# A change to a kernel

A Trainium2 kernel in raw Bass for eight cores. Each change is traced through the code before it is run; then its result is given, and at the end why.

## The inputs

From the reference program:

~~~python
kernel_name = 'mk_seq_preln_d1_jaxref_1024_35d2e1'
def setup_inputs(seed: int = 0):
    np.random.seed(seed)
    _w = jnp.asarray
    def _L0_attn_setup():
        import jax, jax.numpy as jnp
        import numpy as np
        EMBED = 1024
        N_HEAD = 16
        HEAD_DIM = EMBED // N_HEAD
        key = jax.random.key(seed)
        ks = jax.random.split(key, 9)
        def xavier(k, shape, fan_in, fan_out):
            bound = float(np.sqrt(6.0 / (fan_in + fan_out)))
            return jax.random.uniform(k, shape, jnp.float32, -bound, bound)
        x = jax.random.normal(ks[0], (4, 2048, EMBED), jnp.float32)
        wq = xavier(ks[1], (N_HEAD, EMBED, HEAD_DIM), EMBED, HEAD_DIM)
        wk = xavier(ks[2], (N_HEAD, EMBED, HEAD_DIM), EMBED, HEAD_DIM)
        wv = xavier(ks[3], (N_HEAD, EMBED, HEAD_DIM), EMBED, HEAD_DIM)
        bq = jnp.zeros((N_HEAD, 1, HEAD_DIM), jnp.float32)
        bk = jnp.zeros((N_HEAD, 1, HEAD_DIM), jnp.float32)
        bv = jnp.zeros((N_HEAD, 1, HEAD_DIM), jnp.float32)
        bnd = 1.0 / float(np.sqrt(EMBED))
        wo = jax.random.uniform(ks[4], (EMBED, EMBED), jnp.float32, -bnd, bnd)
        bo = jax.random.uniform(ks[5], (EMBED,), jnp.float32, -bnd, bnd)
        return {'x': x, 'wq': wq, 'bq': bq, 'wk': wk, 'bk': bk, 'wv': wv, 'bv': bv, 'wo': wo, 'bo': bo}
    _L0_attn_in = _L0_attn_setup()
    def _L0_ffn_setup():
        import jax, jax.numpy as jnp
        import numpy as np
        D_IN, D_HID = (1024, 4096)
        def _ternary(key, shape):
            return jax.random.randint(key, shape, -1, 2).astype(jnp.float32)
        def _tlin(x, w, s):
            return jnp.einsum('bsi,oi->bso', x, w) * s
        key = jax.random.key(seed)
        ks = jax.random.split(key, 12)
        inv = lambda fan: 1.0 / np.sqrt(fan).astype(np.float32)
        return {'x': jax.random.normal(ks[0], (4, 2048, D_IN), dtype=jnp.float32), 'w1_w': _ternary(ks[1], (D_HID, D_IN)), 'w1_s': jax.random.uniform(ks[2], (D_HID,), dtype=jnp.float32) * inv(D_IN), 'w2_w': _ternary(ks[3], (D_HID, D_IN)), 'w2_s': jax.random.uniform(ks[4], (D_HID,), dtype=jnp.float32) * inv(D_IN), 'h1_w': _ternary(ks[5], (D_HID, D_HID)), 'h1_s': jax.random.uniform(ks[6], (D_HID,), dtype=jnp.float32) * inv(D_HID), 'h2_w': _ternary(ks[7], (D_HID, D_HID)), 'h2_s': jax.random.uniform(ks[8], (D_HID,), dtype=jnp.float32) * inv(D_HID), 'w3_w': _ternary(ks[9], (D_IN, D_HID)), 'w3_s': jax.random.uniform(ks[10], (D_IN,), dtype=jnp.float32) * inv(D_HID)}
    _L0_ffn_in = _L0_ffn_setup()
    _d = {
        "L0_attn_x": _L0_attn_in["x"],
        "L0_attn_wq": _L0_attn_in["wq"],
        "L0_attn_bq": _L0_attn_in["bq"],
        "L0_attn_wk": _L0_attn_in["wk"],
        "L0_attn_bk": _L0_attn_in["bk"],
        "L0_attn_wv": _L0_attn_in["wv"],
        "L0_attn_bv": _L0_attn_in["bv"],
        "L0_attn_wo": _L0_attn_in["wo"],
        "L0_attn_bo": _L0_attn_in["bo"],
        "L0_ffn_w1_w": _L0_ffn_in["w1_w"],
        "L0_ffn_w1_s": _L0_ffn_in["w1_s"],
        "L0_ffn_w2_w": _L0_ffn_in["w2_w"],
        "L0_ffn_w2_s": _L0_ffn_in["w2_s"],
        "L0_ffn_h1_w": _L0_ffn_in["h1_w"],
        "L0_ffn_h1_s": _L0_ffn_in["h1_s"],
        "L0_ffn_h2_w": _L0_ffn_in["h2_w"],
        "L0_ffn_h2_s": _L0_ffn_in["h2_s"],
        "L0_ffn_w3_w": _L0_ffn_in["w3_w"],
        "L0_ffn_w3_s": _L0_ffn_in["w3_s"],
    }
    _x0 = _d["L0_attn_x"]
    _d["L0_attn_x"] = jax.random.normal(jax.random.fold_in(jax.random.key(seed), 1), (8, 2048, 1024), dtype=_x0.dtype)
    del _x0
    return _d
~~~

## The kernel

This version passes the check below. Parts that the changes do not touch are left out, as marked.

~~~python
import itertools
import numpy as np
from contextlib import ExitStack
import concourse.bass as bass
import concourse.mybir as mybir
from concourse.bass_utils import run_bass_kernel_spmd
F32 = mybir.dt.float32
BF16 = mybir.dt.bfloat16
AF = mybir.ActivationFunctionType
ALU = mybir.AluOpType
AX = mybir.AxisListType
B, S, D, H, E, HID = 8, 2048, 1024, 16, 64, 4096
KD = D // 128
# ... lines 14 to 32 left out
def side_items():
# ... lines 34 to 46 left out
    window(OSTART, OSTART + 56, *[("o", m) for m in range(KD)], ("l", 0), ("l", 1))
    return out
def rounds_of(item):
    return 1 if item[0] in ("nk", "nq") else KD
GROUPS = tuple((a, a + 2) for a in range(0, TC, 2))
LANDS = (7, 9, 11, 13, 16, 18.5, 21, 23, 25.5, 28, 33, 36, 38.5, 41, 43.5, 46, 37)
def input_order():
    jobs, users, left, came = {}, {}, {}, {}
    def job(name, eng, us, after, prio, lag):
        jobs[name] = (eng, us, prio, lag)
        left[name] = len(after)
        came[name] = 0.0
        for a in after:
            users.setdefault(a, []).append(name)
    for c in range(TC):
        g = [i for i, (a, b) in enumerate(GROUPS) if a <= c < b][0]
        job(("x", c), "in", 0.0, [], 0, 0.0)
        job(("bn", c), "DVE", 1.6, [("x", c)], (2, c), 0.1)
        job(("nz", c), "ACT", 1.19, [("nw", g)] + ([("tr", c - 4)] if c >= 4 else []), (1, c), 0.1)
        job(("tr", c), "PE", 0.55, [("nz", c)] + ([("kt", c - 2)] if c >= 2 else []), (0, c), 0.2)
        job(("kt", c), "ACT", 0.97, [("tr", c)], (1, c), 0.1)
        job(("v", c), "PE", 1.74, [("kt", c), ("wv", 0)] + ([("kv", c - 2)] if c >= 2 else []), (3, c), 0.2)
        job(("kv", c), "DVE", 0.7, [("v", c)], (3, c), 0.1)
    job(("wv", 0), "in", 0.0, [], 0, 0.0)
    for g, (a, b) in enumerate(GROUPS):
        job(("ve", g), "DVE", 0.2, [("bn", b - 1)], (1, g), 0.1)
        job(("rw", g), "ACT", 0.5, [("ve", g)], (0, g), 0.1)
        job(("nw", g), "DVE", 1.35, [("rw", g)], (0, g), 0.1)
    for x, (w, blk) in enumerate((("k", 0), ("q", 0), ("k", 1), ("q", 1), ("k", 2), ("k", 3))):
        after = [("kt", 4 * blk + 3)] + ([("kq", x - 1 if x == 5 else x - 2)] if x >= 2 else [])
        job(("qk", x), "PE", 1.74, after, (2 if x < 5 else 0, x), 0.2)
        job(("kq", x), "ACT", 0.7, [("qk", x)], (2 if x < 5 else 0, x), 0.1)
    for x, need in enumerate((("kq", 3), ("kq", 3), ("kq", 5))):
        job(("sq", x), "DVE", 0.75, [need] + ([("nm", 0)] if x == 2 else []), (2, 20 + x) if x < 2 else (0, 20), 0.1)
        job(("nm", x), "PE", 0.43, [("sq", x)] + ([("fm", x - 1)] if x else [("kq", 4)]), (1, x), 0.2)
        job(("fm", x), "DVE", 1.5, [("nm", x)], (2, 30 + x) if x < 2 else (0, 30), 0.1)
    soon = [(LANDS[n[1]] if n[0] == "x" else LANDS[TC] if n[0] == "wv" else 0.0, n) for n in jobs if not left[n]]
    ready = {"PE": [], "ACT": [], "DVE": []}
# ... lines 85 to 89 left out
    while ("fm", 2) not in begun:
        for t, n in sorted(y for y in soon if y[0] <= now + 1e-9):
            soon.remove((t, n))
            if jobs[n][0] == "in":
# ... lines 94 to 97 left out
                continue
            ready[jobs[n][0]].append(n)
        if any(t <= now + 1e-9 for t, n in soon):
            continue
# ... lines 102 to 120 left out
def pe_pick(ready, rank, val, now):
    best = None
    for n in ready:
        if n[0] == "S":
            return n
        if n[0] == "V":
            turn = n[2] != val["way"]
            if n[1] != val["next"][n[2]] or (turn and now < val["end"] + TURN - 1e-9):
                continue
# ... lines 130 to 136 left out
def timetable(side, norms, late_values):
# ... lines 138 to 140 left out
    def job(name, eng, us, after, prio, lag=None):
        after = [a for a in after if a is not None]
        eng_of[name], took[name], left[name], rank[name] = eng, us, len(after), prio
        late[name] = {"PE": 0.27, "ACT": 0.08, "DVE": 0.1, "SP": 2.3}[eng] if lag is None else lag
        users.setdefault(name, [])
        for a in after:
            users.setdefault(a, []).append(name)
    for c in late_values:
        job(("vs", c, 0), "PE", 1.75, [("vk", c - 2)] if c - 2 in late_values else [], (1, -50.0 + c))
        job(("vk", c), "DVE", 0.7, [("vs", c, 0)], (0, 0))
    for it in range(NS):
# ... lines 152 to 154 left out
        after = [("E", it - 2) if it >= 2 else None]
        if it % 32 == 0 and (j or h):
            after += [("F", at[("q", j, h)])] + ([("F", at[("k", j, 1)])] if j and not h else [])
        job(("S", it), "PE", 0.216, after, (0, 0))
        after = [("S", it)] + ([("V", it - NPB, 0), ("V", it - NPB, 1)] if it >= NPB else [])
        if it % 32 == 0:
            after += [("M", x) for x in (norms.index(("nq", j, h)), norms.index(("nk", j, 1))) if x >= 3]
        job(("E", it), "ACT", 1.1, after, (1, it))
        after = [("E", it)] + ([("C", I - 1)] if c == 0 and I else [])
        if I == 0 and c in late_values:
            after += [("vk", c)]
        if c == 0 and j == 4 and h == 0:
            after += [("F", at[("v", 7)])]
        for o in range(2):
            job(("V", it, o), "PE", 0.216, after, (1, it + VLAG))
        if c == TC - 1 and I < NB - 1:
            job(("C", I), "DVE", 1.4, [("V", it, 0), ("V", it, 1), ("D", I - 2) if I >= 2 else None], (0, 0))
            job(("DR", I), "SP", 1.1, [("C", I), ("RC", I - 1) if I else None], (0, it))
            job(("RC", I), "DVE", 0.25, [("DR", I)], (1, 0))
            job(("DB", I), "SP", 4.5, [("RC", I), ("D", I - 1) if I else None], (0, it), 4.0)
            job(("D", I), "DVE", 1.4, [("DB", I)], (2, 0))
    total, done = {}, {}
    for x, a, b in side:
        total[a] = total.get(a, 0) + 2 * rounds_of(x) + 6
    for x, (item, a, b) in enumerate(side):
        kind, nr = item[0], rounds_of(item)
        free = ("F", x - 1) if x else None
        want = done.get(a, 0)
        done[a] = want + 2 * nr + 6
        if kind == "l":
            job(("R", x, 0), "PE", 1.0, [free, ("ST", KD - 1)], (1, a))
            job(("F", x), "DVE", 2.2, [("R", x, 0)], (1, 0))
            job(("VA", item[1]), "DVE", 1.0, [("F", x)], (1, 0))
            continue
        for r in range(2 * nr):
            after = ([free] if x else [("vk", c) for c in late_values]) if r == 0 else [("R", x, r - 1)] if r == nr else []
            if kind in ("nk", "nq") and r == 0:
                after += [("Q", norms.index(item))]
            if kind == "o" and r == 0:
                after += [("D", 2 * (8 + NBOTH) - 1)]
            job(("R", x, r), "PE", 0.216, after, (1, a + (b - a) * (want + r + 3) / total[a]))
        last = [("R", x, 2 * nr - 1)]
        if kind in ("q", "k"):
            n = norms.index(("n" + kind,) + item[1:])
            job(("F", x), "DVE", 1.3, last, (1, 0))
            job(("Q", n), "DVE", 0.75, [("F", x)] + ([("R", at[norms[n - 2]], 1)] if n >= 5 else []), (2, 0))
        elif kind == "v":
            job(("F", x), "DVE", 1.4, last, (1, 0))
        elif kind in ("nq", "nk"):
            n = norms.index(item)
            job(("F", x), "DVE", 1.3, last, (1, 0))
# ... lines 206 to 220 stand in the diff
    gate = {n for n in eng_of if n[0] == "R" and n[2] > 0}
    held = set()
    came = {n: 0.0 for n in eng_of}
    soon = [(0.0, n) for n in eng_of if not left[n]]
    val = {"next": [0, 0], "way": 0, "end": -9.0}
    now, n_left, step = 0.0, len(eng_of), {"PE": -1, "ACT": 0}
    while n_left:
        for t, n in [y for y in soon if y[0] <= now + 1e-9]:
            soon.remove((t, n))
            if n in gate:
                held.add(n)
            else:
                ready[eng_of[n]].append(n)
        moved = False
        for e in engines:
            while ready[e] and busy[e] <= now + 1e-9:
                if e == "PE":
                    pick = pe_pick(ready[e], rank, val, now)
                    if pick is None:
                        break
                else:
                    pick = min(ready[e], key=lambda y: (rank[y][0], came[y] if rank[y][0] else 0, rank[y], str(y)))
                ready[e].remove(pick)
                if pick[0] == "S":
                    step["PE"] = pick[1]
                elif pick[0] == "E":
                    step["ACT"] = pick[1]
                else:
                    steps[e][step["PE" if e == "PE" else "ACT"]].append(pick)
                busy[e] = now + took[pick]
                if pick[0] == "V":
                    val["next"][pick[2]] = pick[1] + 1
                    val["way"], val["end"] = pick[2], busy[e]
                n_left -= 1
                moved = True
                for u in users[pick]:
                    left[u] -= 1
                    came[u] = max(came[u], now + took[pick] + late[pick])
                    if not left[u]:
                        soon.append((came[u], u))
                nxt = ("R", pick[1], pick[2] + 1) if pick[0] == "R" else None
                if nxt in gate:
                    gate.remove(nxt)
                    if nxt in held:
# ... lines 265 to 267 left out
        later += [busy[e] for e in engines if ready[e] and busy[e] > now + 1e-9]
        if ready["PE"] and busy["PE"] <= now + 1e-9:
# ... lines 270 to 275 left out
def build_nc():
    nc = bass.Bass("TRN2", target_bir_lowering=False)
    xst = nc.dram_tensor("xst", [128, KD * S], F32, kind="ExternalInput").ap()
# ... lines 279 to 287 left out
    w1_d = nc.dram_tensor("w1", [KH, 128, KD * 128], F32, kind="ExternalInput").ap()
    w2_d = nc.dram_tensor("w2", [KH, 128, KD * 128], F32, kind="ExternalInput").ap()
    h1_d = nc.dram_tensor("h1", [KH, 128, KH * 128], F32, kind="ExternalInput").ap()
    h2_d = nc.dram_tensor("h2", [KH, 128, KH * 128], F32, kind="ExternalInput").ap()
    w3_d = nc.dram_tensor("w3", [KD, 128, KH * 128], F32, kind="ExternalInput").ap()
# ... lines 293 to 296 left out
    s3_d = nc.dram_tensor("s3", [128, KD], F32, kind="ExternalInput").ap()
    out_fm = nc.dram_tensor("out_fm", [128, KD * S], F32, kind="ExternalOutput").ap()
    x2hbm = nc.dram_tensor("x2hbm", [128, KD * S], F32, kind="Internal").ap()
    xn1d = nc.dram_tensor("xn1d", [128, KD * THALF], BF16, kind="Internal").ap()
# ... lines 301 to 310 left out
    s3_sb = nc.alloc_sbuf_tensor("s3_sb", [128, KD], F32)[:]
# ... lines 312 to 333 left out
    lnacc = [at("lnacc0", 159744, 2048, F32), at("lnacc1", 147456, 2048, F32)]
    lnm = [at("lnm0", 81920, 1024, F32), at("lnm1", 159744, 1024, F32)]
    lnv = [at("lnv0", 86016, 1024, F32), at("lnv1", 163840, 1024, F32)]
    lntmp2 = [x[:, 0:1024] for x in lnacc]
    lntmp = [x[:, 1024:2048] for x in lnacc]
# ... lines 339 to 372 left out
    with es:
        s_v = es.enter_context(nc.semaphore("s_v"))
        def vop(v, meth, *a, **kw):
            v.wait_ge(s_v, n["v"])
            getattr(v, meth)(*a, **kw).then_inc(s_v, 1)
            n["v"] += 1
            return n["v"]
        units, blocks = UNITS, BLOCKS
        side = side_items()
        items = [x for x, a, b in side]
        idx_of = {it_: x for x, it_ in enumerate(items)}
        norms = [("nq", 0, 0), ("nk", 0, 0), ("nk", 0, 1)] + [x for x in items if x[0] in ("nq", "nk")]
        norm_no = {x: i for i, x in enumerate(norms)}
        pf_before = [sum(1 for y in items[:x] if y[0] != "o") for x in range(len(items) + 1)]
        first, late_values, late_evictions = input_order()
        steps = timetable(side, norms, late_values)
        rounds_until, seen = {}, {}
        for p in itertools.chain(*steps["PE"]):
            if p[0] == "V":
                seen[p[1]] = seen.get(p[1], 0) + 1
                rounds_until[p[1]] = sum(seen.values())
        wloads = [("k", 0, 2), ("q", 0, 0), ("k", 1, 3), ("q", 1, 1)]
        for j in range(2, 8):
            wloads += [("k", j, 2 + j % 2), ("q", j, j % 2)]
        wloads += [("q4", 5, 0), ("q4", 6, 3)]
        wbuf = {}
        wcnt = [0] * 4
        for w, j, b in wloads:
            wcnt[b] += 1
            wbuf[(w, j)] = (b, 16 * wcnt[b])
        def wkey(w, j, h):
            return ("q4", j) if w == "q" and h == 1 and NBOTH <= j <= 6 else (w, j)
        def last_user(w, j):
            us = [x for x, y in enumerate(items) if y[0] in ("q", "k") and wkey(*y) == (w, j)]
            return max(us) + 1 if us else 0
        def vbase(c, j):
            return (((j // 4) * TC + c) * 4 + j % 4) * 192
        def v_out(c, grp):
            o = vbase(c, 4 * grp)
            return v_sb[:, o:o + 768].rearrange("p (j t e) -> p j t e", t=3, e=64)[:, :, 0:3:2, :]
        def x2p(b, m):
            if b < 2:
                return x2a[b][:, m * 512:(m + 1) * 512]
            return x2b[2 * (b - 2) + m // 4][:, (m % 4) * 512:(m % 4 + 1) * 512]
        sem = {}
        for nm in ("x0", "x1", "x2", "x3", "x4", "x5", "x6", "x7", "bqk", "bv", "cst", "id", "on",
                   "wv0", "wv1", "wo", "wb0", "wb1", "wb2", "wb3", "vone", "bqs",
                   "bst", "bag", "ve", "lnl", "rt", "nw", "ap", "xt", "t", "te", "qp", "qe", "vp", "vev",
# ... lines 421 to 427 stand in the diff
        worder = [m for i in range(NP) for m in (i, i + NP)]
        stages = []
        free = [7, 8]
        cur = dict(zip(("B11", "B22", "T1", "T3", "T4", "T6", "T7"), range(7)))
        g0 = 0
        for hf in range(2):
            stages.append(("w12", hf, dict(cur), list(free), None, None))
            for lay in ("h1", "h2"):
                nxt = {"B11": free[0], "B22": free[1], "T1": cur["T1"], "T3": cur["T3"],
                       "T4": cur["T4"], "T6": cur["B22"], "T7": cur["B11"]}
                stages.append((lay, hf, dict(cur), list(free), nxt, g0))
                free = [cur["T6"], cur["T7"]]
                cur = nxt
                g0 += NP
            stages.append(("w3", hf, dict(cur), list(free), None, g0))
            g0 += NP3
        GH = 2 * NP + NP3
        xn = [mats[7], mats[stages[3][3][0]]]
        xr_o = [stages[3][3][1], stages[7][3][1]]
        lsrc = {"h1": h1_d, "h2": h2_d, "w3": w3_d}
        lsc = {"h1": sh1_sb, "h2": sh2_sb}
        psrc = []
        for lay, hf, ins_, fr, nxt, gb in stages:
            if lay in ("h1", "h2"):
                psrc += [(lay, i, i + NP) for i in range(NP)]
            elif lay == "w3":
                psrc += [(lay, i, i + NP3) for i in range(NP3)]
        SN = {"S5": 0, "S2": 1, "S1": 2, "S6": 3, "S7": 4}
        def ssum(name):
            return wsum[:, SN[name] * 2048:(SN[name] + 1) * 2048]
        def ablk(g, name):
            o = (g % 2) * 8192 + {"A11": 0, "A12": 1, "A21": 2, "A22": 3}[name] * 2048
            return raw[:, o:o + 2048]
        def wslot(idx):
            o = 8192 + 4096 + (idx % 4) * 1024
            return raw[:, o:o + 1024]
        def pt(p):
            o = (p % 2) * 1024
            return btile[:, o:o + 512], btile[:, o + 512:o + 1024]
        def bound(lay, hf):
            return None if lay is None else hf * 2 + (1 if lay == "h2" else 0)
        for nm in ("w1", "w2", "m5", "m2", "m3", "m4", "m1", "m6", "m7",
                   "silu", "y5", "b12", "b21", "b22", "b11",
                   "gate", "t12", "T", "s", "x1s", "ca", "c22", "cb", "c11",
# ... lines 472 to 476 left out
        with nc.psum_tensor("ps_f", [128, 4096], F32) as ps_f:
# ... lines 478 to 480 left out
            def half(c, which):
                o = (c % 2) * 2048 + which * 1024
                return ps_f[:, o:o + 1024]
            def pbank(b):
                return ps_f[:, b * 512:(b + 1) * 512]
            with nc.Block() as blk:
                def xres_load(g, x):
                    b, m = (x % 2, x // 2) if x < 16 else (2 + (x - 16) // 8, x % 8)
                    if x >= 4:
                        g.wait_ge(sem["x2e"], x - 3)
                    g.dma_start(xres[:, (x % 4) * 512:(x % 4 + 1) * 512],
                                xst[:, m * S + b * 512: m * S + (b + 1) * 512]
                                ).then_inc(sem["xr%d" % (x % 4)], 16)
                @blk.gpsimd
                def _(g):
                    def load_w(w, j):
                        b, val = wbuf[(w, j)]
                        src = (wk_d if w == "k" else wq_d)[:, j * 1024:(j + 1) * 1024]
                        g.dma_start(wqk[:, b * 1024:(b + 1) * 1024], src).then_inc(sem["wb%d" % b], 16)
                    def load_v(grp):
                        g.dma_start(wv_sb.rearrange("p (k n c) -> p k n c", n=2, c=512)[:, :, grp, :],
                                    wv_d.rearrange("p (k n c) -> p k n c", n=2, c=512)[:, :, grp, :]
                                    ).then_inc(sem["wv%d" % grp], 16)
                    g.dma_start(ident, ident_c).then_inc(sem["id"], 16)
                    load_w("k", 0)
                    load_w("q", 0)
                    g.dma_start(ones_bf, ones_c).then_inc(sem["on"], 16)
                    g.wait_ge(sem["xt"], 6)
                    load_v(0)
                    g.wait_ge(sem["xt"], 13)
                    load_w("k", 1)
                    load_w("q", 1)
                    load_v(1)
                    content = {b: (w, j) for w, j, b in wloads[:4]}
                    for w, j, b in wloads[4:]:
                        u = last_user(*content[b])
                        if u:
                            g.wait_ge(sem["pd"], u)
                        else:
                            g.wait_ge(sem["qp"], 6)
                        load_w(w, j)
                        content[b] = (w, j)
                        if j in (6, 7) and w != "q4":
                            g.wait_ge(sem["pd"], idx_of[("v", 7)] + 1)
                            g.wait_ge(sem["vp"], TC)
# ... lines 526 to 533 stand in the diff
                        if c >= 8:
                            sy.wait_ge(sem["xt"], c - 7)
                        sy.dma_start(xin(c), xtm_d[c]).then_inc(sem["x%d" % (c % 8)], 16)
                    load_x(0)
                    load_x(1)
                    sy.dma_start(bqs, bq_d).then_inc(sem["bqk"], 16)
                    sy.dma_start(bks, bk_d).then_inc(sem["bqk"], 16)
                    for c in range(2, 8):
                        load_x(c)
                    sy.dma_start(bvrep_sb, bv_d).then_inc(sem["bv"], 16)
                    for c in range(8, TC):
                        load_x(c)
                    for dst, src in ((ones_f, ones_c), (bo_sb, bo_d), (s1_sb, s1_d), (s2_sb, s2_d),
                                     (sh1_sb, sh1_d), (sh2_sb, sh2_d), (s3_sb, s3_d)):
                        sy.dma_start(dst, src).then_inc(sem["cst"], 16)
                    def den_rows(I):
                        sy.wait_ge(sem["ev"], 2 * (I + 1))
                        if I >= 1:
                            sy.wait_ge(sem["rc"], I)
                        sy.dma_start(den[:, 0:4], sE[I % 2][64:65, :]).then_inc(sem["da"], 16)
                        sy.dma_start(den[:, 4:8], sO[I % 2][0:1, :]).then_inc(sem["da"], 16)
                    def den_rep(I):
                        sy.wait_ge(sem["rc"], I + 1)
                        sy.dma_start(dend[2 * I], rden[:, 0:4]).then_inc(sem["db"], 16)
                        sy.dma_start(dend[2 * I + 1], rden[:, 4:8]).then_inc(sem["db"], 16)
                        sy.wait_ge(sem["db"], 32 * (I + 1))
                        if I >= 1:
                            sy.wait_ge(sem["ml"], 2 * I)
                        sy.dma_start(rb[0:64, :], dend[2 * I:2 * I + 1].partition_broadcast(64)
                                     ).then_inc(sem["dc"], 16)
                        sy.dma_start(rb[64:128, :], dend[2 * I + 1:2 * I + 2].partition_broadcast(64)
                                     ).then_inc(sem["dc"], 16)
                    def store_x2(m, b):
                        sy.wait_ge(sem["x2e"], 2 * m + b + 1)
                        sy.dma_start(x2hbm[:, m * S + b * 512: m * S + (b + 1) * 512],
                                     x2p(b, m)).then_inc(sem["st0"], 16)
                    for it in range(NS):
                        for kind, y in steps["SP"][it]:
                            if kind == "DR":
                                den_rows(y)
                            elif kind == "DB":
                                den_rep(y)
                            else:
                                store_x2(y // 2, y % 2)
                    den_rows(NB - 1)
                    den_rep(NB - 1)
                    for x in range(16):
                        b, m = 2 + x // 8, x % 8
                        sy.wait_ge(sem["x2e"], 16 + x + 1)
                        sy.dma_start(x2hbm[:, m * S + b * 512: m * S + (b + 1) * 512],
                                     x2p(b, m)).then_inc(sem["st1"], 16)
                @blk.tensor
                def _(t):
                    def transposes(c):
# ... lines 588 to 593 left out
                        for k in range(KD):
# ... lines 595 to 599 left out
                    def first_qk(x):
# ... lines 601 to 607 left out
                        for k in range(KD):
                            ins = t.matmul(pbank(qk0_bank[x]),
# ... lines 610 to 612 left out
                                           start=(k == 0), stop=(k == KD - 1))
                        ins.then_inc(sem["qp"], 1)
                    def v_chunk(c):
# ... lines 616 to 620 left out
                        for k in range(KD):
                            ins = t.matmul(pbank(6 + c % 2),
# ... lines 623 to 625 left out
                                           start=(k == 0), stop=(k == KD - 1))
# ... lines 627 to 640 left out
                    for kind, x in first["PE"]:
# ... lines 642 to 697 left out
                    def banks_free(x):
                        if x == 0:
                            t.wait_ge(sem["vev"], TC)
                        elif items[x - 1][0] == "o":
                            t.wait_ge(sem["x2e"], 2 * items[x - 1][1] + 2)
# ... lines 703 to 722 left out
                    def side_round(x, r):
                        item = items[x]
                        kind = item[0]
                        if kind == "l":
                            banks_free(x)
                            t.wait_ge(sem["acc1"], 2 * (item[1] + 1))
                            t.wait_ge(sem["cst"], 16 * 7)
                            t.matmul(pbank(6), ones_f, lnacc[0][:, item[1] * 1024: item[1] * 1024 + 512],
                                     start=True, stop=True)
                            t.matmul(pbank(7), ones_f, lnacc[0][:, item[1] * 1024 + 512: item[1] * 1024 + 1024],
                                     start=True, stop=True).then_inc(sem["pd"], 1)
                            return
                        nr = 1 if kind in ("nq", "nk") else KD
# ... lines 736 to 761 left out
                    for it in range(NS):
                        scores(it)
                        for kind, x, r in steps["PE"][it]:
# ... lines 765 to 821 left out
                def ln_mean_var(v, h, b, p0, p1, done_sem):
                    mb = lnm[h][:, b * 512:(b + 1) * 512]
                    vb = lnv[h][:, b * 512:(b + 1) * 512]
                    vop(v, "tensor_scalar_mul", mb, p0, 1.0 / D)
                    vop(v, "tensor_mul", vb, mb, mb)
                    v.wait_ge(s_v, n["v"])
                    v.scalar_tensor_tensor(vb, p1, 1.0 / D, vb, ALU.mult, ALU.subtract).then_inc(done_sem, 1)
                def ln_newton(v, h, ue, y):
                    vop(v, "tensor_mul", ue, ue, y)
                    vop(v, "tensor_mul", ue, ue, y)
                    vop(v, "tensor_scalar", ue, ue, -0.5, 1.5, ALU.mult, ALU.add)
                    vop(v, "tensor_mul", y, y, ue)
                def ln_apply(v, h, m, b, x, done_sem):
                    tmp = lntmp[h][:, (x % 2) * 512:(x % 2 + 1) * 512]
                    vop(v, "tensor_sub", tmp, x2p(2 * h + b, m), lnm[h][:, b * 512:(b + 1) * 512])
                    v.wait_ge(s_v, n["v"])
                    v.tensor_mul(mats[7 + h][:, m * 1024 + b * 512: m * 1024 + (b + 1) * 512], tmp,
                                 lnv[h][:, b * 512:(b + 1) * 512]).then_inc(done_sem, 1)
                @blk.vector
                def _(v):
# ... lines 842 to 906 left out
                    for kind, x in first["DVE"]:
# ... lines 908 to 926 left out
                    v.memset(vones[:, 64:128, 1, :], 1.0).then_inc(sem["vone"], 1)
                    def keep_block(I):
                        v.wait_ge(sem["rnd"], 2 * TC * (I + 1))
                        if I >= 2:
                            v.wait_ge(sem["ml"], 2 * (I - 1))
                        v.tensor_copy(sE[I % 2], pbank(4)).then_inc(sem["ev"], 1)
                        v.tensor_copy(sO[I % 2], pbank(5)).then_inc(sem["ev"], 1)
                    def recip(I):
                        v.wait_ge(sem["da"], 32 * (I + 1))
                        v.reciprocal(rden, den).then_inc(sem["rc"], 1)
                    def divide(I):
                        j, qb = blocks[I]
                        o = j * S + qb * 512
                        v.wait_ge(sem["dc"], 32 * (I + 1))
                        v.tensor_mul(q_sb[0:64, o:o + 512], sE[I % 2][0:64, :], rb[0:64, :]).then_inc(sem["ml"], 1)
                        v.tensor_mul(q_sb[64:128, o:o + 512], sO[I % 2][64:128, :], rb[64:128, :]).then_inc(sem["ml"], 1)
                    def finish(x):
                        item = items[x]
                        kind = item[0]
                        v.wait_ge(sem["pd"], x + 1)
                        if kind in ("q", "k"):
                            kind, j, h = item
                            dst, bias = (q_sb, bqs) if kind == "q" else (k_sb, bks)
                            o = j * S + h * 1024
                            v.tensor_scalar(dst[:, o:o + 1024], ps_f[:, 3072:4096], QS, bias[:, j:j + 1],
                                            ALU.mult, ALU.add).then_inc(sem["pf"], 1)
                        elif kind == "v":
                            ins = None
                            for u in range(2):
                                ins = v.tensor_add(
                                    v_out(2 * item[1] + u, 1),
                                    pbank(6 + u).rearrange("p (j t e) -> p j t e", t=2, e=64),
                                    bvrep_sb[:, 512:1024].rearrange("p (j t e) -> p j t e", t=2, e=64))
                            ins.then_inc(sem["pf"], 1)
                        elif kind == "o":
                            m = item[1]
                            for b in range(2):
                                xs = (2 * m + b) % 4
                                v.wait_ge(sem["xr%d" % xs], 16 * ((2 * m + b) // 4 + 1))
                                v.scalar_tensor_tensor(x2p(b, m), pbank(6 + b), bo_sb[:, m:m + 1],
                                                       xres[:, xs * 512:(xs + 1) * 512], ALU.add, ALU.add
                                                       ).then_inc(sem["x2e"], 1)
                        elif kind == "l":
                            ln_mean_var(v, 0, item[1], pbank(6), pbank(7), sem["pf"])
# ... lines 971 to 994 stand in the diff
                            if kind == "C":
                                keep_block(y)
                            elif kind == "vk":
                                keep_v(y)
                            elif kind == "RC":
                                recip(y)
                            elif kind == "D":
                                divide(y)
                            elif kind == "F":
                                finish(y)
                            elif kind == "Q":
                                made = (norms[y][0][1],) + norms[y][1:]
                                v.wait_ge(sem["pf"], pf_before[idx_of[made] + 1])
                                squares(norms[y])
# ... lines 1009 to 1016 stand in the diff
                                vop(v, "tensor_scalar_add", lntmp2[0][:, y * 512:(y + 1) * 512], vb, LN_EPS)
                                v.wait_ge(s_v, n["v"])
                                v.tensor_scalar_add(vb, vb, LN_EPS).then_inc(sem["va"], 1)
                            elif kind == "RS":
                                v.wait_ge(sem["rl"], 1)
                                ln_newton(v, 0, lntmp2[0], lnv[0])
                            else:
                                ln_apply(v, 0, y // 2, y % 2, y, sem["xn0"])
                    keep_block(NB - 1)
                    def unit(x):
                        b, m = 2 + x // 8, x % 8
                        y = 16 + x
                        v.wait_ge(sem["wp"], x + 1)
                        v.wait_ge(sem["xr%d" % (y % 4)], 16 * (y // 4 + 1))
                        v.scalar_tensor_tensor(x2p(b, m), pbank((6, 7, 4, 5)[x % 4]), bo_sb[:, m:m + 1],
                                               xres[:, (y % 4) * 512:(y % 4 + 1) * 512], ALU.add, ALU.add
                                               ).then_inc(sem["x2e"], 1)
                    def unit_sums(x):
                        b, m = x // 8, x % 8
                        sa = lnacc[1][:, b * 1024: b * 1024 + 512]
                        qa = lnacc[1][:, b * 1024 + 512: b * 1024 + 1024]
                        v.wait_ge(sem["x2e"], 16 + x + 1)
                        if m == 0:
                            vop(v, "tensor_copy", sa, x2p(2 + b, m))
                        else:
                            vop(v, "tensor_add", sa, sa, x2p(2 + b, m))
                        v.wait_ge(sem["sqa"], x + 1)
                        if m >= 1:
                            v.wait_ge(sem["acc1"], 4 + x)
                        sq = sqt[:, (x % 2) * 512:(x % 2 + 1) * 512]
                        if m == 0:
                            v.tensor_copy(qa, sq).then_inc(sem["acc1"], 1)
                        else:
                            v.tensor_add(qa, qa, sq).then_inc(sem["acc1"], 1)
                    for x in range(16):
                        if x == 12:
                            v.wait_ge(sem["st0"], 16 * 16)
                        unit(x)
                        if x == 0:
                            recip(NB - 1)
                        if x == 5:
                            divide(NB - 1)
                        if x >= 1:
                            unit_sums(x - 1)
                        if x == 14:
                            v.wait_ge(sem["l1"], 1)
                            ln_mean_var(v, 1, 0, pbank(2), pbank(3), sem["l1r"])
                    unit_sums(15)
                @blk.scalar
                def _(sc):
                    for x in range(16):
                        b, m = 2 + x // 8, x % 8
                        sc.wait_ge(sem["x2e"], 16 + x + 1)
                        if x >= 2:
                            sc.wait_ge(sem["acc1"], 4 + x - 1)
                        if x == 0:
                            sc.wait_ge(sem["rnd"], 2 * NS)
                        sc.activation(sqt[:, (x % 2) * 512:(x % 2 + 1) * 512], x2p(b, m), AF.Square
                                      ).then_inc(sem["sqa"], 1)
                def ln1_sums(t, b, pb):
                    t.wait_ge(sem["acc1"], 4 + 8 * (b + 1))
                    t.matmul(pbank(pb), ones_f, lnacc[1][:, b * 1024: b * 1024 + 512],
                             start=True, stop=True)
                    t.matmul(pbank(pb + 1), ones_f, lnacc[1][:, b * 1024 + 512: b * 1024 + 1024],
                             start=True, stop=True).then_inc(sem["l1"], 1)
                @blk.tensor
                def _(t):
                    for x in range(16):
# ... lines 1085 to 1090 left out
                        elif x >= 4:
                            t.wait_ge(sem["x2e"], 16 + x - 3)
# ... lines 1093 to 1100 left out
                        ins.then_inc(sem["wp"], 1)
# ... lines 1102 to 1105 left out
                def _(g):
# ... lines 1107 to 1137 left out
                    for hf in range(2):
# ... lines 1139 to 1147 left out
                        if hf == 0:
                            for x in range(16, 24):
                                xres_load(g, x)
# ... lines 1151 to 1153 left out
                        for q in range(4):
                            wtile(hf, hf * 4 * NP + q)
                            if hf == 0:
                                xres_load(g, 24 + 2 * q)
                                xres_load(g, 25 + 2 * q)
                        if hf == 1:
                            top(pg + 1)
                        for q in range(4, 4 * NP):
                            wtile(hf, hf * 4 * NP + q)
                            if hf == 0 and q == 11:
                                g.wait_ge(sem["wp"], 16)
# ... lines 1165 to 1167 left out
                            elif hf == 0 and q == 35:
                                g.wait_ge(sem["x2e"], 32)
# ... lines 1170 to 1175 left out
                def _(sy):
                    sy.wait_ge(sem["ln1"], 16)
# ... lines 1178 to 1226 left out
                def _(t):
# ... lines 1228 to 1237 left out
                    for lay, hf, mi, fr, nxt, gb in stages:
                        if lay == "w12":
                            for q in range(2 * NP):
# ... lines 1241 to 1243 left out
                                elif hf == 0 and q == 1:
                                    t.wait_ge(sem["x2e"], 16 + 14)
                                    ln1_sums(t, 1, 6)
                                    t.wait_ge(sem["x2e"], 32)
# ... lines 1248 to 1252 left out
                                for second in range(2):
# ... lines 1254 to 1257 left out
                                    elif second:
                                        t.wait_ge(sem["l1r"], c + 1)
                                    wt = wslot(idx)
                                    ins = None
                                    for k in range(KD):
                                        for nn in range(2):
                                            ins = t.matmul(
# ... lines 1265 to 1267 left out
                                                start=(k == 0), stop=(k == KD - 1))
                                    ins.then_inc(sem["w2" if second else "w1"], 1)
                            continue
# ... lines 1271 to 1321 left out
                def _(sc):
                    sc.wait_ge(sem["ml"], 2 * NB)
                    for lay, hf, mi, fr, nxt, gb in stages:
                        if lay == "w12":
                            for q in range(2 * NP):
                                c = hf * 2 * NP + q
                                m = worder[q]
                                if hf == 0 and q == 2:
                                    sc.wait_ge(sem["va1"], 2)
                                    sc.activation(lnv[1], lnv[1], AF.Ln).then_inc(sem["lnx"], 1)
                                    sc.wait_ge(sem["lnx"], 2)
                                    sc.activation(lnv[1], lnv[1], AF.Exp, scale=-0.5).then_inc(sem["rl1"], 1)
# ... lines 1334 to 1341 left out
                            continue
                        for i in range(NP3 if lay == "w3" else NP):
# ... lines 1344 to 1350 left out
                            if lay == "w3":
                                continue
# ... lines 1353 to 1383 left out
                def _(v):
# ... lines 1385 to 1408 left out
                    for lay, hf, mi, fr, nxt, gb in stages:
                        if lay == "w12":
                            for q in range(2 * NP):
# ... lines 1412 to 1439 left out
                                if hf == 0 and q == 0:
                                    v.wait_ge(sem["l1"], 2)
                                    ln_mean_var(v, 1, 1, pbank(6), pbank(7), sem["l1r"])
                                    v.wait_ge(sem["l1r"], 2)
                                    v.tensor_scalar_add(lntmp2[1], lnv[1], LN_EPS).then_inc(sem["va1"], 1)
                                    v.wait_ge(sem["va1"], 1)
                                    v.tensor_scalar_add(lnv[1], lnv[1], LN_EPS).then_inc(sem["va1"], 1)
                                elif hf == 0 and q == 2:
                                    v.wait_ge(sem["rl1"], 1)
                                    ln_newton(v, 1, lntmp2[1], lnv[1])
                                elif hf == 0 and 3 <= q < 11:
                                    for b in range(2):
                                        ln_apply(v, 1, q - 3, b, b, sem["ln1"])
                                if lo:
                                    continue
# ... lines 1455 to 1466 left out
                            continue
# ... lines 1468 to 1569 left out
def kernel(**inputs):
# ... lines 1571 to 1581 left out
    wq_st = np.ascontiguousarray(
        wq_m.reshape(KD, 128, NPAIR, 128).transpose(1, 2, 0, 3).reshape(128, 8192))
    wk_st = np.ascontiguousarray(
        wk_m.reshape(KD, 128, NPAIR, 128).transpose(1, 2, 0, 3).reshape(128, 8192))
    wv_st = np.ascontiguousarray(
        wv_m.reshape(KD, 128, D).transpose(1, 0, 2).reshape(128, 8192))
    woT = np.ascontiguousarray(np.asarray(ins["L0_attn_wo"], np.float32).T)
    wo_st = np.ascontiguousarray(
        woT.reshape(KD, 128, KD, 128).transpose(1, 2, 0, 3).reshape(128, 8192))
# ... lines 1591 to 1598 left out
    bo_st = np.ascontiguousarray(np.asarray(ins["L0_attn_bo"], np.float32).reshape(KD, 128).T)
# ... lines 1600 to 1608 left out
    s3_st = np.ascontiguousarray(np.asarray(ins["L0_ffn_w3_s"], np.float32).reshape(KD, 128).T)
    nc = build_nc()
    in_maps = []
    for c in range(B):
        xc = np.ascontiguousarray(
            x[c].T.reshape(KD, 128, S).transpose(1, 0, 2).reshape(128, KD * S))
# ... lines 1615 to 1622 left out
    for c in range(B):
        o = np.asarray(res.results[c]["out_fm"], np.float32)
        outs.append(o.reshape(128, KD, S).transpose(1, 0, 2).reshape(D, S).T)
    return np.ascontiguousarray(np.stack(outs, 0))
~~~

## The check

Each version is built for the chip and then run in the instruction-level simulator with its race detector on. The run must end, and the outputs must be finite and agree with the reference within bounds. A version can fail by a data race, a semaphore race, a deadlock, NaN or inf, wrong values, a read of memory that it has not written, or a refusal by the build. The simulator fills memory that was never written with NaN and refuses most reads of bytes that still belong to an earlier tile. The race detector takes semaphore waits and drains, with what follows from them, as order. Queue order serves between TensorE's matmuls and transposes, except in the row-tile case below; on another engine it does not order a compute instruction's write after an earlier compute instruction's read, whatever the distance. It also counts as data races, when nothing orders them, two engines on one PSUM bank and 32-partition quadrant, reads included; two matmuls from different row tiles of one tiling mode into one bank and quadrant; and two Pool instructions in which different Q7 cores both read or both write the same 16 partitions, the cores being counted from each operand's start partition. A wait on an engine's compute instruction covers its earlier compute instructions. Most reads of SBUF or PSUM bytes last written under another tensor's name are refused, padding included.

## Change 1, to the kernel above

~~~diff
--- before.py
+++ after.py
@@ -206,15 +206,15 @@
             job(("M", n), "DVE", 0.5, [("F", x)], (1, 0))
         else:
             m = item[1]
-            job(("F", x), "DVE", 1.5, last + ([("ST", m - 1)] if m else []), (1, 0))
-            job(("ST", m), "DVE", 4.2 if m else 2.8, [("F", x)], (3, 0))
+            job(("F", x), "DVE", 1.5, last, (1, 0))
+            job(("ST", m), "POOL", 7.2 if m else 4.6, [("F", x)], (0, m), 0.2)
             for y in (2 * m, 2 * m + 1):
                 job(("X", y), "SP", 0.6, [("F", x)], (1, y), 4.0)
     for y in range(16):
         job(("A", y), "DVE", 1.4, [("RS", 0)], (4, y))
     job(("RT", 0), "ACT", 2.4, [("VA", 0), ("VA", 1)], (0, 0), 0.2)
     job(("RS", 0), "DVE", 4.8, [("RT", 0)], (1, 0))
-    engines = ("PE", "ACT", "DVE", "SP")
+    engines = ("PE", "ACT", "DVE", "SP", "POOL")
     ready = {e: [] for e in engines}
     busy = {e: 0.0 for e in engines}
     steps = {e: [[] for _ in range(NS)] for e in engines}
@@ -421,7 +421,7 @@
                    "sq", "n", "rd", "km", "cn",
                    "scx", "exp", "rnd", "ev", "pd", "ab", "pf", "da", "rc", "db", "dc", "ml",
                    "xr0", "xr1", "xr2", "xr3", "x2e", "st0", "st1", "va", "lnx", "rl", "xn0",
-                   "wp", "sqa", "l1", "l1r", "ln1", "acc1", "va1", "rl1"):
+                   "wp", "sqa", "l1", "l1r", "ln1", "acc1", "va1", "rl1", "g"):
             sem[nm] = es.enter_context(nc.semaphore("a_" + nm))
         NP = 16
         NP3 = KD // 2
@@ -526,8 +526,29 @@
                             o = 2048 * (2 * (j - 6) + (w == "q"))
                             g.dma_start(wo_sb[:, o:o + 2048], wo_d[:, o:o + 2048]).then_inc(sem["wo"], 16)
                     g.wait_ge(sem["pd"], idx_of[("q", 7, 1)] + 1)
-                    for x in range(16):
+                    for x in range(4):
                         xres_load(g, x)
+                    def x2_sums(m):
+                        for b in range(2):
+                            sa = lnacc[0][:, b * 1024: b * 1024 + 512]
+                            qa = lnacc[0][:, b * 1024 + 512: b * 1024 + 1024]
+                            y = 6 * m + 3 * b
+                            g.wait_ge(sem["x2e"], 2 * m + b + 1)
+                            if m == 0:
+                                g.tensor_copy(sa, x2p(b, m)).then_inc(sem["g"], 1)
+                                g.tensor_mul(qa, x2p(b, m), x2p(b, m)).then_inc(sem["g"], 2)
+                                continue
+                            tmp = lnm[0][:, b * 512:(b + 1) * 512]
+                            g.wait_ge(sem["g"], y - 3)
+                            g.tensor_mul(tmp, x2p(b, m), x2p(b, m)).then_inc(sem["g"], 1)
+                            g.tensor_add(sa, sa, x2p(b, m)).then_inc(sem["acc1" if m == KD - 1 else "g"], 1)
+                            g.wait_ge(sem["g"], y + (1 if m == KD - 1 else 2))
+                            g.tensor_add(qa, qa, tmp).then_inc(sem["acc1" if m == KD - 1 else "g"], 1)
+                    for m in range(KD):
+                        for x in (2 * m + 4, 2 * m + 5):
+                            if x < 16:
+                                xres_load(g, x)
+                        x2_sums(m)
                 @blk.sync
                 def _(sy):
                     def load_x(c):
@@ -971,24 +992,6 @@
                         else:
                             v.reduce_max(nmx[:, norm_no[item]:norm_no[item] + 1], ps_f[:, 3072:4096], axis=AX.X
                                          ).then_inc(sem["pf"], 1)
-                    def x2_sums(m):
-                        for b in range(2):
-                            v.wait_ge(sem["x2e"], 2 * m + b + 1)
-                            sa = lnacc[0][:, b * 1024: b * 1024 + 512]
-                            qa = lnacc[0][:, b * 1024 + 512: b * 1024 + 1024]
-                            if m == 0:
-                                vop(v, "tensor_copy", sa, x2p(b, m))
-                                vop(v, "tensor_mul", qa, x2p(b, m), x2p(b, m))
-                                continue
-                            tmp = lnm[0][:, b * 512:(b + 1) * 512]
-                            vop(v, "tensor_mul", tmp, x2p(b, m), x2p(b, m))
-                            v.wait_ge(s_v, n["v"])
-                            if m < KD - 1:
-                                vop(v, "tensor_add", sa, sa, x2p(b, m))
-                                vop(v, "tensor_add", qa, qa, tmp)
-                            else:
-                                v.tensor_add(sa, sa, x2p(b, m)).then_inc(sem["acc1"], 1)
-                                v.tensor_add(qa, qa, tmp).then_inc(sem["acc1"], 1)
                     v.wait_ge(sem["cst"], 16 * 7)
                     for it in range(NS):
                         for kind, y in steps["DVE"][it]:
@@ -1009,8 +1012,6 @@
                             elif kind == "M":
                                 v.wait_ge(sem["pf"], pf_before[idx_of[norms[y]] + 1])
                                 guard(norms[y])
-                            elif kind == "ST":
-                                x2_sums(y)
                             elif kind == "VA":
                                 v.wait_ge(sem["pf"], pf_before[idx_of[("l", y)] + 1])
                                 vb = lnv[0][:, y * 512:(y + 1) * 512]
~~~

### Trace

1. Hunks in order.
   - Timetable: `("F", x)` for an "o" item loses its dependence on `("ST", m - 1)`. `("ST", m)` moves from "DVE" to a new engine "POOL" in `engines`, so `steps["POOL"]` exists.
   - Semaphores: "g" is added to the name tuple.
   - Pool block: the loop of 16 `xres_load` calls becomes 4 loads. A new `x2_sums(m)` follows on gpsimd, with loads 2m+4 and 2m+5 placed before each call. It touches `lnacc[0]`, `lnm[0]`, `x2p(0..1, m)`, x2e, g and acc1.
   - Vector block: `x2_sums` is removed.
   - Vector dispatch: the "ST" branch is removed.

2. Timetable. `job(("R", x, 0), "PE", 1.0, [free, ("ST", KD - 1)], (1, a))` still names an existing job, because ST is still created, now on POOL. The pick line `steps[e][step["PE" if e == "PE" else "ACT"]].append(pick)` handles any engine name through the ACT step. The kernel never reads `steps["POOL"]` in the printed lines; Pool runs its own static loop. With the ST jobs off the DVE list, the final `else` branch of the dispatch (`ln_apply`) receives only "A" jobs. This closes. Some simulation lines (265-267, 270-275) are left out and are not relied on.

3. Could the reordered loads stall the residual path?
   - `xres_load` for x >= 4 waits `x2e >= x - 3`. Loads 0 to 3 go out with no wait on `x2e`.
   - `finish` for o0 needs `xr0` and `xr1` at 16, which loads 0 and 1 supply, giving x2e = 1, 2. At m=0 Pool issues load 4 (x2e >= 1) and load 5 (x2e >= 2), then `x2_sums(0)`.
   - At m=1, loads 6 and 7 wait for 3 and 4, which o1 supplies from slots 2 and 3.
   - At m=5, loads 14 and 15 wait for 11 and 12, which is o5 on slots 2 and 3, filled by loads 10 and 11 during m=3.
   - At m=6 and m=7 the test `if x < 16` drops the loads.

   No cycle arises here. The later loads start at x=16, as before.

4. Are the new Pool operands legal? `sa`, `qa`, `tmp` and `x2p(b, m)` for b < 2 are SBUF views (`lnacc`, `lnm`, `x2a`), all 512 columns of fp32. The PSUM skill page forbids GpSimd any PSUM operand, and none appears. `tensor_copy`, `tensor_mul` and `tensor_add` on full 128-partition tiles keep each Q7 core on its own 16 partitions.

5. Semaphore g at m=0.
   - b=0: the copy adds 1 and the multiply adds 2, giving 3.
   - b=1: the copy adds 1 and the multiply adds 2, giving 6.

   All increments come from one engine's compute instructions, and a wait on an engine's compute instruction covers its earlier compute instructions. So g >= 3 means both b=0 instructions are done. Before the copies, `g.wait_ge(sem["x2e"], 2 * m + b + 1)` covers the DVE writer of `x2p`.

6. m=1, first trip of the general path.
   - b=0, y=6: wait g >= 3, so `sa` and `qa` for b=0 are ready. tmp multiply takes g to 7, `sa` add to 8. Wait g >= y+2 = 8, then `qa` add takes g to 9.
   - b=1, y=9: wait g >= 6. Multiply to 10, `sa` to 11, wait 11, `qa` to 12.

   Is tmp reused too soon? At m=2, b=0, y=12 the wait is g >= 9, which is the `qa` add that read this tmp half. The overwrite is ordered.

7. Middle trip, m=4.
   - b=0: y=24. Entering value is 6*4 = 24. Wait 21 (the b=0 `qa` of m=3 ends at 18+3 = 21). Then 25, 26, wait 26, then 27.
   - b=1: y=27, wait 24, then 28, 29, wait 29, then 30.

   The formula value equals the running count as long as every instruction increments g. After m=6 the total is 42.

8. Last trip, m = KD-1 = 7, where only the tmp multiply increments g; both adds go to acc1 through `sem["acc1" if m == KD - 1 else "g"]`.
   - b=0: y=42. Wait `y - 3` = 39, met by 42. tmp multiply takes g to 43. `sa` add takes acc1 to 1. Wait `y + (1 if m == KD - 1 else 2)` = 43, met. `qa` add takes acc1 to 2.
   - b=1: y = 6*7 + 3 = 45. Wait 42, met. tmp multiply takes g to 44. `sa` add takes acc1 to 3. The next wait is y+1 = 46.

   Does anything bring g from 44 to 46? In b=0 the two adds went to acc1, so y, which assumes three g increments per b, is two ahead. The sum is 6 (m=0) + 6*6 (m=1..6) + 2 (m=7) = 44.

9. Could another instruction increment g? It is a new name in the tuple, and no printed line outside `x2_sums` uses it as a target. Lines 472-476 are left out; the later name list would at most concern FFN stages, and Pool reaches those only after this block. So 46 is not reached, and Pool stops before its last `qa` add.

10. What hangs from it?
    - The "l" side round runs on TensorE: `t.wait_ge(sem["acc1"], 2 * (item[1] + 1))`. For ("l", 0) that needs 2 and is met. For ("l", 1) it needs 4, but acc1 stays at 3 because the fourth increment is the `qa` add behind the stuck wait.
    - Could DVE's later `unit_sums` supply the fourth acc1 increment? DVE must first pass `finish` of ("l", 1), which waits pd from that same PE round.

    PE therefore stops in the attention loop, and DVE waits behind PE. Pool, PE and DVE are all held for ever, on every schedule.

11. Remaining places: data races before the hang.
    - DVE overwrites `lnm[0]` half 0 in `ln_mean_var` after pd of ("l", 0). PE waited for acc1 >= 2, which covers the b=0 `qa` add that read tmp.
    - Half 1 lies behind acc1 >= 4 and is not reached.
    - The first Pool writes of `lnacc[0]` and `lnm[0]` come after x2e, so DVE's earlier work and what it waited for are covered. Who used those addresses before stands in lines left out.
    - `x2p` is only read by Pool and by the SP stores.

    No race shows in the printed lines.

12. Weighing. The unequal count at m=7, b=1 is certain: a wait for 46 on a semaphore that ends at 44. A race with earlier occupants of those addresses is only possible and rests on unseen lines. A hang is forecast, met near the end of the attention phase.

Verdict before the run: it deadlocks (chance of passing: 2 in 100).

### Result

The version deadlocked.

~~~text
DeadlockException: Deadlock detected!
simulate(): machine quiescent with 5 timeline(s) still parked — deadlock:
  Core 0: PL is stuck at I-298 (EventSemaphore, just before kernel.py:546): a_g (Sem173) is 44 and must be >= 46. Everything found on this core that adds to it has run; PL I-296 (TensorTensor, kernel.py:543) is the last in program order.
  Core 0: DVE is stuck at I-10543 (EventSemaphore, just before kernel.py:377): a_pd (Sem146) is 75 and must be >= 76. PE I-7745 (Matmult, kernel.py:753) would add 1, but comes 3 instructions after I-7742, where PE is stuck.
  Core 0: PE is stuck at I-7742 (EventSemaphore, just before kernel.py:751): a_acc1 (Sem170) is 3 and must be >= 4. PL I-299 (TensorTensor, kernel.py:546) would add 1, but comes 1 instruction after I-298, where PL is stuck; 16 more instructions would add to it.
  Core 0: ACT is stuck at I-9615 (EventSemaphore, just before kernel.py:835): a_scx (Sem142) is 486 and must be >= 487. PE I-7748 (Matmult, kernel.py:685) would add 1, but comes 6 instructions after I-7742, where PE is stuck; 25 more instructions would add to it.
  Core 0: SP is stuck at I-696 (EventSemaphore, just before kernel.py:574): a_ev (Sem145) is 60 and must be >= 62. DVE I-10577 (TensorCopy, kernel.py:953) would add 1, but comes 34 instructions after I-10543, where DVE is stuck; 3 more instructions would add to it.
~~~

## Trying a fix

Step 8 found this: Pool's wait before kernel.py:546 is the m=7, b=1 wait, where y+1 is 46 while a_g ends at 44. Both b=0 adds went to acc1. PE's a_acc1 at 3 of 4 follows, as step 10 says. The wait must ask 44.

~~~diff
--- before.py
+++ after.py
@@ -543,5 +543,5 @@
                             g.tensor_mul(tmp, x2p(b, m), x2p(b, m)).then_inc(sem["g"], 1)
                             g.tensor_add(sa, sa, x2p(b, m)).then_inc(sem["acc1" if m == KD - 1 else "g"], 1)
-                            g.wait_ge(sem["g"], y + (1 if m == KD - 1 else 2))
+                            g.wait_ge(sem["g"], y + (1 - 2 * b if m == KD - 1 else 2))
                             g.tensor_add(qa, qa, tmp).then_inc(sem["acc1" if m == KD - 1 else "g"], 1)
                     for m in range(KD):
~~~

The last round now waits for 43 at b=0 and 44 at b=1, exactly the counts its squares bring; earlier rounds keep y + 2, and the entry wait y - 3 is still 42 at b=1. acc1 then reaches 4 and releases PE. Nothing printed shows a further race, since DVE reuses lnm[0] only after pd. The remaining risk is a fault beyond the old stop, in the new timetable order or left-out lines. Chance of passing: 88 in 100.

The patched version passed the check.

The run confirms that 43 and 44 are reached and that the simulator finds no further deadlock, race or wrong value; the patched version was not run on a chip. The patch cures the fault. It alters one wait value, and only at m=7, b=1, where 44 still orders the last `qa` add after its `tmp` multiply. No overlap and no part of the move to Pool is given up, and the other waits on g need no change.

## Why change 1 failed

A wait for at least a count can end only if the increments that can run without it add up to at least that count. Before the change the code kept this by itself: `vop` waited for `n["v"]` and raised it at each increment of `s_v`, and the last two adds of each half went round `vop`, so they never entered the count.

A chip would hang too: the code leaves the semaphore short, and the Trainium skill's page "Debugging Trainium Hangs" names unsatisfiable semaphore waits as a cause.

The trace in hindsight. The forecast before the run was right. Step 8 decided it, and step 10 followed it to acc1.

The counts hold when recounted: 6 at m=0, 36 over m=1 to 6, 2 at m=7, sum 44; m=4 enters at 24 and leaves at 30; loads 14 and 15 at m=5 wait for x2e 11 and 12.

Step 9 rested partly on left-out lines for other increments of g; the message settles that doubt, since everything found that adds to it has run. Step 11 left earlier occupants of `lnacc[0]` and `lnm[0]` open; the patched version keeps those accesses and passed, so the simulator reports no race there.

To carry over. When work moves to another engine and its waits use a computed count, recount the semaphore in the trip where some increments go to a different semaphore: each wait value must be no more than the increments that can come without that wait, and high enough to cover the instruction that the wait is there for.
